# A change to a kernel

A Trainium2 kernel in raw Bass. Each change is traced through the code before it is run; then its result is given, and at the end why.

## The inputs

From the reference program:

~~~python
kernel_name = 'mk_adaln_d1_jaxref_r8_b235f4'
_drawn_inputs = setup_inputs
def setup_inputs(seed: int=0):
    np.random.seed(seed)
    _w = jnp.asarray
    def _L0_attn_setup():
        import jax, jax.numpy as jnp
        import numpy as np
        DIM = 128
        HEADS = 16
        DIM_HEAD = 64
        key = jax.random.key(seed)
        ks = jax.random.split(key, 6)
        inner = HEADS * DIM_HEAD
        s = lambda fan_in: 1.0 / np.sqrt(fan_in)
        return {'x': jax.random.normal(ks[0], (4, 512, DIM), dtype=jnp.float32), 'W_qkv': jax.random.normal(ks[1], (DIM, inner * 3), dtype=jnp.float32) * s(DIM), 'W_f': jax.random.normal(ks[2], (DIM_HEAD, DIM_HEAD), dtype=jnp.float32) * s(DIM_HEAD), 'b_f': jax.random.normal(ks[3], (DIM_HEAD,), dtype=jnp.float32) * 0.01, 'W_out': jax.random.normal(ks[4], (inner, DIM), dtype=jnp.float32) * s(inner), 'b_out': jax.random.normal(ks[5], (DIM,), dtype=jnp.float32) * 0.01}
    _L0_attn_in = _L0_attn_setup()
    def _L0_ffn_setup():
        import jax, jax.numpy as jnp
        import numpy as np
        D_MODEL = 128
        D_FFN = 256
        N_EXPERTS = 8
        TOP_K = 2
        B, S = (2, 256)
        LN_EPS = 1e-05
        key = jax.random.key(seed)
        ks = jax.random.split(key, 6)
        scale = 0.02
        x = jax.random.normal(ks[0], (B, S, D_MODEL), dtype=jnp.float32)
        w_router = jax.random.normal(ks[1], (N_EXPERTS, D_MODEL), dtype=jnp.float32) * scale
        w_gate = jax.random.normal(ks[2], (N_EXPERTS, D_FFN, D_MODEL), dtype=jnp.float32) * scale
        w_up = jax.random.normal(ks[3], (N_EXPERTS, D_FFN, D_MODEL), dtype=jnp.float32) * scale
        w_down = jax.random.normal(ks[4], (N_EXPERTS, D_MODEL, D_FFN), dtype=jnp.float32) * scale
        ln_gamma = jnp.ones((D_MODEL,), dtype=jnp.float32)
        ln_beta = jnp.zeros((D_MODEL,), dtype=jnp.float32)
        return {'x': x, 'w_router': w_router, 'w_gate': w_gate, 'w_up': w_up, 'w_down': w_down, 'ln_gamma': ln_gamma, 'ln_beta': ln_beta}
    _L0_ffn_in = _L0_ffn_setup()
    _L0_c = _w((lambda *s: np.random.randn(*s).astype(np.float32) * 0.05)(4, 128))
    _L0_wmod = _w((lambda *s: np.random.randn(*s).astype(np.float32) * 0.05)(128, 6 * 128) * 128 ** (-0.5))
    _d = {'L0_attn_x': _L0_attn_in['x'], 'L0_attn_W_qkv': _L0_attn_in['W_qkv'], 'L0_attn_W_f': _L0_attn_in['W_f'], 'L0_attn_b_f': _L0_attn_in['b_f'], 'L0_attn_W_out': _L0_attn_in['W_out'], 'L0_attn_b_out': _L0_attn_in['b_out'], 'L0_ffn_w_router': _L0_ffn_in['w_router'], 'L0_ffn_w_gate': _L0_ffn_in['w_gate'], 'L0_ffn_w_up': _L0_ffn_in['w_up'], 'L0_ffn_w_down': _L0_ffn_in['w_down'], 'L0_ffn_ln_gamma': _L0_ffn_in['ln_gamma'], 'L0_ffn_ln_beta': _L0_ffn_in['ln_beta'], 'L0_c': _L0_c, 'L0_wmod': _L0_wmod}
    _x0 = _d['L0_attn_x']
    _d['L0_attn_x'] = jax.random.normal(jax.random.fold_in(jax.random.key(seed), 1), (4, 1024, 128), dtype=_x0.dtype)
    del _x0
    return _d
def setup_inputs(seed=0):
    import zlib
    import numpy as np
    out = dict(_drawn_inputs(seed))
    spreads = {'L0_ffn_ln_gamma': (1.0, 0.2), 'L0_ffn_ln_beta': (0.0, 0.324)}
    factors = {'L0_attn_W_f': 3.586, 'L0_attn_b_f': 8.0, 'L0_attn_b_out': 4.715}
    for name, (base, spread) in spreads.items():
        noise = np.random.default_rng([zlib.crc32(name.encode()), seed]).standard_normal(out[name].shape)
        drawn = base * np.exp(spread * noise) if base else spread * noise
        out[name] = jnp.asarray(drawn.astype(out[name].dtype))
    for name, factor in factors.items():
        out[name] = (out[name] * factor).astype(out[name].dtype)
    return out
~~~

## The kernel

This version passes the check below. Parts that the changes do not touch are left out, as marked.

~~~python
from contextlib import ExitStack
import concourse.bass as bass
from concourse import mybir
ALU = mybir.AluOpType
ACT = mybir.ActivationFunctionType
F32 = mybir.dt.float32
F32R = mybir.dt.float32r
BF16 = mybir.dt.bfloat16
U32 = mybir.dt.uint32
AX_X = mybir.AxisListType.X
P = 128
def build_block(nc, x, wqkv, wf, bf, wout, bout, wrouter, wgate, wup, wdown, gamma, beta, cond, wmod, out):
    B, N, C = x.shape
    D = wf.shape[0]
    INNER = wout.shape[0]
    H = INNER // D
    E, F, _ = wgate.shape
    T = N // P
    G = T // 4
    NJ = INNER // P
    S = (2 * N + E * (P - 1)) // P
    NQ = (S + 3) // 4
    EPS = 1e-5
    BIG = 3.0e38
    assert C == P and D == 64 and H == 2 * NJ and F == 2 * P and T == 8 and E == 8 and G == 2
    ctx = ExitStack()
    with ctx:
# ... lines 28 to 31 left out
        ident = sb("ident", [P, P])
# ... lines 33 to 35 left out
        sel = sb("sel", [P, NJ, P], F32R)
        head_mask = sb("head_mask", [P, NJ, H])
        iota_e = sb("iota_e", [P, T, E])
        step128 = sb("step128", [P, E, T])
        before = sb("before", [P, E, E])
        iota_s = sb("iota_s", [P, S, E])
        neg_half = sb("neg_half", [P, T])
        nothing = sb("nothing", [P, 1])
        wqk_hi = sb("wqk_hi", [P, 2, INNER], F32R)
        wqk_lo = sb("wqk_lo", [P, 2, INNER], F32R)
        vo = sb("vo", [P, H, P])
# ... lines 47 to 57 left out
        q_act = sb("q_act", [P, G, NJ, 4 * P])
        flat = q_act[:, :, :, :].rearrange("p g j n -> p (g j n)")
# ... lines 60 to 62 left out
        hs = sb("hs", [P, S, P])
        y_sb = hs
# ... lines 65 to 81 left out
        ks_bd = sb("ks_bd", [P, NJ, H])
        m_sb = sb("m_sb", [P, NJ, P])
        norm_sb = sb("norm_sb", [H, 4 * P])
        recip_in = sb("recip_in", [P, 4, H])
        recip = sb("recip", [P, 4, 2 * 32])
        r_parts = sb("r_parts", [P, G, 4 * P], F32R)
        c_b = gt_sb[:, 0:B * P].rearrange("p (b c) -> p b c", c=P)
        qn = arena_a[:, 0:INNER].rearrange("p (a n) -> p a n", a=2)
        at_sb = arena_a[:, INNER:2 * INNER].rearrange("p (a n) -> p a n", a=2)
# ... lines 91 to 93 left out
        x2 = arena_t[:, INNER:2 * INNER].rearrange("p (t c) -> p t c", c=P)
# ... lines 95 to 117 left out
        passed = sb("passed", [P, S, E])
        owner = sb("owner", [P, S])
        owner_i = sb("owner_i", [P, 2, S], U32)
# ... lines 121 to 138 left out
        hs_end = flat[:, 4096:4096 + S * P].rearrange("p (s c) -> p s c", c=P)
        bank = [ctx.enter_context(nc.psum_tensor(f"bank{i}", [P, 512], F32)) for i in range(8)]
        rows_in = nc.dram_tensor("rows_in", [S * P, P], F32, kind="Internal").ap()
        rows_out = nc.dram_tensor("rows_out", [S * P, P], F32, kind="Internal").ap()
# ... lines 143 to 152 left out
        names = """x_in x_used var1 rstd1 var2 rstd2 var3 rstd3 h_ready w_ready ht_full ht_act ht_dve k_full k_biased k_relu
            g_done k_added q_full q_ready gt_copied ksum_full ks_ready m_full m_copied norm_full norm_copied normt_full
            r_ready rt_full r_hi r_lo rb_full qn_ready out_done at_copied att_full ga_ready x2_ready h2_ready h2t_full
            h2t_copied logit_full gap_ready tanh_done picks_ready rank_full owner_ready route_ready scattered ft_full
            ft_hi ft_lo gu_full silu_done hid_ready hidt_full hidt_copied y_full y_copied y_stored y1_weighed y_taken
            res_ready stored""".split()
        sm = {n: sem(n) for n in names}
# ... lines 160 to 165 left out
        def quad(q):
            return range(4 * q, min(4 * q + 4, S))
        block = ctx.enter_context(nc.Block())
        @block.sync
        def _(sp):
# ... lines 171 to 184 left out
            for row, src in ((bf_row, bf), (gamma_row, gamma), (beta_row, beta)):
                sp.dma_start(row[:, :], src.partition_broadcast(P)).then_inc(in_rows, 16)
            sp.dma_start(bout_col[:, :], bout.rearrange("(e a) -> e a", a=1)).then_inc(in_rows, 16)
            sp.wait_ge(zeroed, 3)
            sp.dma_start(rows_in.rearrange("(s p) c -> p s c", p=P), hs[:, :, :]).then_inc(sm["stored"], 16)
# ... lines 190 to 200 left out
            def store_rows(b):
                for q in range(NQ):
                    n = len(quad(q))
                    sp.wait_ge(sm["y_copied"], b * S + 4 * q + n)
# ... lines 205 to 214 left out
            def step(b, prev):
                sp.wait_ge(sm["x2_ready"], prev * G + G)
                load_x(b + 1)
                load_rows(prev, hs)
# ... lines 219 to 228 left out
            load_rows(B - 2, hs)
# ... lines 230 to 238 left out
        def _(pool):
# ... lines 240 to 248 left out
            pool.memset(hs[:, :, :], 0.0).then_inc(zeroed, 1)
            pool.memset(ident[:, :], 0.0)
# ... lines 251 to 260 left out
            select(ident[:, :], ALU.not_equal, 1.0, 0, [[-1, P]], 1)
            select(lower_bf[:, :], ALU.is_gt, 0.0, 0, [[1, P]], -1)
            sel_v = sel_f[:, :, :].rearrange("p j (s e) -> p j s e", s=2)
            for base in (0, -32):
                select(sel_v, ALU.not_equal, 1.0, base, [[-2, NJ], [-1, 2], [0, D]], 1)
            for s in range(2):
                select(head_mask[s * D:(s + 1) * D, :, :], ALU.not_equal, 1.0, -s, [[-2, NJ], [1, H]], 0)
# ... lines 268 to 272 left out
            link(pool.iota(iota_s[:, :, :], [[1, S], [0, E]], base=0, channel_multiplier=0,
                           allow_small_or_imprecise_dtypes=True))
            pool.memset(ones_col[:, :], 1.0).then_inc(const_ready, 1)
            pool.wait_ge(sm["stored"], 16)
            def rsqrt(k, b):
                _, _, var_e, rstd = norm_of[k]
                pool.wait_ge(sm[f"var{k}"], b + 1)
                pool.tensor_tensor(rstd[:, :], var_e[:, :], neg_half[:, :], ALU.pow).then_inc(sm[f"rstd{k}"], 1)
            def hold(name, value):
# ... lines 282 to 291 stand in the diff
                        pool.wait_ge(sm["k_added"], b * (T - 1) + t - 1)
                    pool.tensor_tensor(k_sum[:, :], kf[:, 0, :] if t == 1 else k_sum[:, :], kf[:, t % 2, :],
                                       ALU.add).then_inc(sm["k_added"], 1)
            def scatter(b, end=0):
                if not (isinstance(b, int) and b == 0):
                    pool.wait_ge(held, 2 * B - 3 if end else b * 2)
                hold("route_ready", b + 1)
                for t in range(T):
                    for k in range(2):
                        at = slots_i[:, end, k * T + t:k * T + t + 1]
                        pool.indirect_dma_start(out=rows_in, out_offset=bass.IndirectOffsetOnAxis(at, 0),
                                                in_=h2[:, t, :], in_offset=None).then_inc(sm["scattered"], 16)
            def gather(b, end=0):
                pool.wait_ge(held, 2 * B - 1 if end else (2 * B - 2 if isinstance(b, int) else b * 2 + 1))
                hold("y_stored", b * (16 * NQ) + 16 * NQ)
                for t in range(T):
                    for k, y_k in enumerate((y1, y2)):
                        at = slots_i[:, end, k * T + t:k * T + t + 1]
# ... lines 310 to 312 left out
            rsqrt(1, 0)
            sum_keys(0)
            rsqrt(1, 1)
            sum_keys(1, 0)
            scatter(0)
            with pool.Fori(1, B - 1) as b:
                rsqrt(1, b + 1)
                gather(b - 1)
                sum_keys(b + 1, b, b - 1)
                scatter(b)
            rsqrt(2, B - 1)
# ... lines 324 to 330 stand in the diff
        def _(act):
            act.dma_start(c_nat[:, :], cond).then_inc(in_cond, 16)
            act.dma_start(wmod_sb[:, :], wmod).then_inc(in_cond, 16)
            act.dma_start(wr_nat[:, :], wrouter).then_inc(in_cond, 16)
            job = [0]
            def evac(dst):
                act.wait_ge(su_full, job[0] + 1)
                src = bank[job[0] % 8][:, 0:512]
                act.activation(dst, src, ACT.Copy).then_inc(su_act, 1)
                job[0] += 1
            act.wait_ge(su_full, 1)
            act.activation(wr_t[:, :], bank[0][:, 0:E], ACT.Copy)
            act.activation(c_t[:, :], bank[0][:, 16:16 + B], ACT.Silu).then_inc(su_act, 1)
            act.wait_ge(su_act, 1)
            for b in range(B):
                act.activation(c_b[:, b, :], c_t[:, b:b + 1].to_broadcast([P, P]), ACT.Copy).then_inc(c_wide, 1)
            job[0] = 1
            act.wait_ge(su_full, 2)
            act.activation(ga_col[:, :, 0], bank[1][:, 0:B], ACT.Copy).then_inc(su_act, 1)
# ... lines 350 to 352 left out
            for k in range(2 * B):
                half = mod[:, (k // 2) * 768 + (k % 2) * 384:(k // 2) * 768 + (k % 2) * 384 + 384]
                act.wait_ge(su_full, job[0] + 1)
                act.activation(half, bank[job[0] % 8][:, 0:384], ACT.Copy).then_inc(su_act, 1)
# ... lines 357 to 365 left out
            def transposed(b):
                for g in range(G):
                    act.wait_ge(sm["ht_full"], b * G + g + 1)
                    act.activation(ht_hi[:, g * 512:g * 512 + 512], bank[g][:, :], ACT.Copy).then_inc(sm["ht_act"], 1)
            def keys(b, routed=None):
                for i in range(2 * T):
                    act.wait_ge(sm["k_biased"], b * 2 * T + i + 1)
                    half = kf[:, (i // 2) % 2, (i % 2) * 512:(i % 2) * 512 + 512]
                    act.activation(half, half, ACT.Relu).then_inc(sm["k_relu"], 1)
                    if routed is not None and i == 2 * 4 + 1:
                        tokens_copied(routed)
                    if routed is not None and i == 2 * 6 + 1:
                        gap_tanh(routed)
            def tokens_copied(b):
                for g in range(G):
                    act.wait_ge(sm["h2t_full"], b * G + g + 1)
                    act.activation(h2t[:, g * 512:g * 512 + 512], bank[6 + g][:, :], ACT.Copy
                                   ).then_inc(sm["h2t_copied"], 1)
            def gap_tanh(b):
                act.wait_ge(sm["gap_ready"], b + 1)
                act.activation(th[:, :], gap[:, :], ACT.Tanh, scale=0.5).then_inc(sm["tanh_done"], 1)
            def q_relu(b, g):
                for j in range(NJ):
                    i = NJ * g + j
                    act.wait_ge(sm["q_full"], b * G * NJ + i + 1)
                    act.activation(q_act[:, g, j, :], bank[Z[i % 3]][:, :], ACT.Relu, bias=bf_col[:, 0:1]
# ... lines 392 to 398 stand in the diff
            def queries(b, combined=None):
                act.wait_ge(sm["g_done"], b * T + T)
                if combined is not None:
                    act.wait_ge(sm["res_ready"], combined + 1)
                for k in range(2):
                    act.activation(gt_sb[:, k * 512:k * 512 + 512], bank[2 + k][:, :], ACT.Copy
                                   ).then_inc(sm["gt_copied"], 1)
                q_relu(b, 0)
                for k in range(4):
                    act.wait_ge(sm["m_full"], b * 4 + k + 1)
                    mb = bank[MB[k]][:, :].rearrange("p (a s d) -> p a s d", a=2, s=2)
                    act.activation(m_sb[0:D, 2 * k:2 * k + 2, :], mb[0:D, :, 0, :], ACT.Copy)
                    act.activation(m_sb[D:P, 2 * k:2 * k + 2, :], mb[D:P, :, 1, :], ACT.Copy
                                   ).then_inc(sm["m_copied"], 1)
# ... lines 413 to 420 stand in the diff
                    if q >= 2:
                        act.wait_ge(sm["gu_full"], b * S + 4 * q - 4)
                    act.activation(hst_hi[:, q % 2, 0:w], bank[FT][:, 0:w], ACT.Copy).then_inc(sm["ft_hi"], 1)
                fhi(0)
                for i in range(S + 1):
                    if i < S:
                        if i % 4 == 0 and i // 4 + 1 < NQ:
                            fhi(i // 4 + 1)
                        act.wait_ge(sm["gu_full"], b * S + i + 1)
                        if i >= 2:
                            act.wait_ge(sm["hid_ready"], b * S + i - 1)
                        act.activation(gate[:, i % 2, :], bank[i % 2][:, 0:F], ACT.Silu).then_inc(sm["silu_done"], 1)
                    if i >= 1:
                        act.wait_ge(sm["hidt_full"], b * S + i)
                        if i >= 3:
# ... lines 436 to 441 stand in the diff
                        gap_tanh(routed)
                    if combined is not None and i == 12:
                        for g in range(G):
                            weigh(combined, g)
            def weigh(b, g, end=0):
                act.wait_ge(sm["w_ready"], b + 1)
                act.wait_ge(gathered[g], b * (16 * T) + 16 * T)
                for t in range(4 * g, 4 * g + 4):
# ... lines 450 to 478 stand in the diff
            act.wait_ge(sm["res_ready"], B - 1)
            for g in range(G):
                weigh(B - 1, g, 1)
        @block.vector
        def _(dve):
            n = [0]
            def link(ins):
# ... lines 486 to 492 left out
            def statistics(k, src):
                stats, mv, var_e, _ = norm_of[k]
                for t in range(T):
                    ins = dve.bn_stats(stats[:, t, :], src[:, t, :])
# ... lines 497 to 501 left out
            def normalise(k, b, dst, src):
                _, mv, _, rstd = norm_of[k]
                dve.wait_ge(sm[f"rstd{k}"], b + 1)
                for t in range(T):
                    ins = dve.tensor_scalar(dst[:, t, :], src[:, t, :], mv[:, t, 0:1], rstd[:, t:t + 1],
# ... lines 507 to 509 left out
            dve.tensor_copy(sel[:, :, :], sel_f[:, :, :]).then_inc(sel_ready, 1)
# ... lines 511 to 542 left out
            dve.memset(r_parts[:, :, :].bitcast(F32), 0.0)
# ... lines 544 to 551 left out
            def h_rest(b):
                for g in range(G):
                    dve.wait_ge(sm["ht_act"], b * G + g + 1)
                    o = g * 512
                    dve.tensor_tensor(ht_lo[:, o:o + 512], bank[g][:, :], ht_hi[:, o:o + 512].bitcast(F32),
                                      ALU.subtract).then_inc(sm["ht_dve"], 1)
            def wide(ap, k=E):
                return ap.unsqueeze(2).to_broadcast([P, ap.shape[1], k])
            def picks(b):
                dve.wait_ge(sm["logit_full"], b + 1)
                link(dve.tensor_copy(logit[:, :, :], bank[5][:, 0:T * E].rearrange("p (t e) -> p t e", e=E)))
                for top, pick in ((top1, pick1), (top2, pick2)):
# ... lines 564 to 569 left out
                    if top is top1:
# ... lines 571 to 575 left out
            def route(b, end=0):
# ... lines 577 to 589 left out
                dve.tensor_copy(slots_i[:, end, :], slots[:, :]).then_inc(sm["route_ready"], 1)
                link(dve.tensor_tensor(tile1[:, :], tile0[:, :], n_tiles[:, :], ALU.add))
                link(dve.tensor_tensor(passed[:, :, :], tile1[:, :].unsqueeze(1).to_broadcast([P, S, E]),
                                       iota_s[:, :, :], ALU.is_le))
                link(dve.tensor_reduce(owner[:, :], passed[:, :, :], AX_X, ALU.add))
                dve.tensor_scalar(owner_i[:, end, :], owner[:, :], float(E - 1), None, ALU.min
                                  ).then_inc(sm["owner_ready"], 1)
                dve.wait_ge(sm["tanh_done"], b + 1)
                dve.tensor_scalar(w2[:, end, :], th[:, :], 0.5, 0.5, ALU.mult, ALU.add)
                dve.tensor_scalar(w1[:, end, :], th[:, :], -0.5, 0.5, ALU.mult, ALU.add).then_inc(sm["w_ready"], 1)
            def norm2(b, part, src=x2):
                if part == 0:
                    dve.wait_ge(sm["x2_ready"], b * G + G)
                    statistics(2, src)
                else:
                    link(normalise(2, b, h2, src))
                    link(dve.tensor_tensor(h2[:, :, :], h2[:, :, :], modrow(b, 4), ALU.mult))
                    dve.tensor_tensor(h2[:, :, :], h2[:, :, :], modrow(b, 3), ALU.add).then_inc(sm["h2_ready"], 1)
            def keys(b, routed=None, combined=None):
# ... lines 609 to 614 stand in the diff
                        dve.wait_ge(sm["k_added"], b * (T - 1) + max(1, t - 2))
                    dst = kf[:, t % 2, (i % 2) * 512:(i % 2) * 512 + 512]
                    dve.tensor_tensor(dst.rearrange("p (h d) -> p h d", d=D),
                                      bank[Z[i % 3]][:, :].rearrange("p (h d) -> p h d", d=D), bias, ALU.add
                                      ).then_inc(sm["k_biased"], 1)
                    if i % 2 and routed is not None:
                        if t == 0:
                            norm2(routed, 0)
                        elif t == 1:
                            norm2(routed, 1)
                        elif t == 5:
                            picks(routed)
# ... lines 627 to 633 stand in the diff
                        elif t == 6:
                            finish(combined)
            def queries(b):
                link(dve.tensor_copy(ga_now[:, :], ga_col[:, :, :].rearrange("p b k -> p (b k)")[:, bass.ds(b * 2, 2)]))
                dve.wait_ge(sm["ksum_full"], b + 1)
                dve.tensor_tensor(ks_bd[:, :, :], head_mask[:, :, :],
                                  bank[5][:, 0:NJ].unsqueeze(2).to_broadcast([P, NJ, H]), ALU.mult
                                  ).then_inc(sm["ks_ready"], 1)
            def recips(b, g):
                dve.wait_ge(sm["normt_full"], b * G + g + 1)
                link(dve.tensor_scalar(recip_in[:, :, :],
                                       bank[6 + g][:, 0:4 * H].rearrange("p (t h) -> p t h", h=H),
                                       1e-6, None, ALU.add))
                link(dve.reciprocal(recip[:, :, 0:H], recip_in[:, :, :]))
                dve.tensor_copy(recip[:, :, 32:32 + H], recip[:, :, 0:H]).then_inc(sm["r_ready"], 1)
            def recips_rest(b, g):
# ... lines 650 to 656 stand in the diff
                    dve.tensor_tensor(hst_lo[:, q % 2, 0:w], bank[FT][:, 0:w],
                                      hst_hi[:, q % 2, 0:w].bitcast(F32), ALU.subtract).then_inc(sm["ft_lo"], 1)
                flo(0)
                for i in range(S + 2):
                    if i < S:
                        if i % 4 == 0 and i // 4 + 1 < NQ:
                            flo(i // 4 + 1)
                        dve.wait_ge(sm["silu_done"], b * S + i + 1)
                        if i >= 2:
                            dve.wait_ge(sm["hidt_full"], b * S + i - 1)
                        dve.tensor_tensor(hid[:, i % 2, :], bank[i % 2][:, F:2 * F], gate[:, i % 2, :], ALU.mult
                                          ).then_inc(sm["hid_ready"], 1)
                    if i >= 2:
                        dve.wait_ge(sm["y_full"], b * S + i - 1)
# ... lines 671 to 677 stand in the diff
                            norm2(routed, 0, x2_end)
                        elif i == 2:
                            norm2(routed, 1, x2_end)
                        elif i == 10:
                            picks(routed)
                        elif i == 14:
                            route(routed, 1)
                    if combined is not None:
                        if i == 12:
                            weigh(combined)
                            statistics(3, y)
                        elif i == 14:
                            normalise_y(combined)
                            finish(combined)
            def onto_x2(b, src):
                dve.wait_ge(sm["stored"], b * 16 + 16)
                dve.tensor_tensor(res[:, :, :], src[:, :, :], modrow(b, 5), ALU.add)
            def weigh(b, end=0, halves=range(G)):
                dve.wait_ge(sm["w_ready"], b + 1)
                for g in halves:
                    dve.wait_ge(sm["y1_weighed"], b * G + g + 1)
                    dve.wait_ge(gathered[g], b * (16 * T) + 16 * T)
# ... lines 700 to 724 stand in the diff
                    dve.tensor_tensor(dst[:, 4 * g:4 * g + 4, :],
                                      bank[6 + g][:, :].rearrange("p (t c) -> p t c", c=P),
                                      x_sb[:, 4 * g:4 * g + 4, :], ALU.add).then_inc(sm["x2_ready"], 1)
            h_rest(0)
            keys(0)
# ... lines 730 to 738 stand in the diff
            with dve.Fori(1, B - 1) as b:
                dve.sem_clear(dve_chain)
# ... lines 741 to 750 stand in the diff
            dve.sem_clear(dve_chain)
            n[0] = 0
# ... lines 753 to 758 stand in the diff
            weigh(B - 1, 1)
            statistics(3, y)
            normalise_y(B - 1)
            finish(B - 1)
        @block.tensor
        def _(pe):
            job = [0]
# ... lines 766 to 777 left out
            pe.transpose(bk[:, 0:E], wr_nat[:, :], ident[0:E, 0:E])
            pe.transpose(bk[:, 16:16 + B], c_nat[:, :], ident[0:B, 0:B]).then_inc(su_full, 1)
# ... lines 780 to 783 left out
            for k in range(6):
                bk = take()
                for i in range(4):
                    o = (4 * k + i) * P
                    ins = pe.transpose(bk[:, i * P:(i + 1) * P], wqkv_nat[:, o:o + P], ident[:, :])
# ... lines 789 to 811 left out
            for e in range(E):
                splits.append(job[0])
                bk = take()
                for i in range(4):
                    src = (wg_nat, wu_nat)[i // 2][:, 2 * e + i % 2, :]
                    ins = pe.transpose(bk[:, i * P:(i + 1) * P], src, ident[:, :])
                ins.then_inc(su_full, 1)
            pe.wait_ge(in_down, 16)
            for k in range(4):
                bk = take()
                for i in range(4):
                    e, f = 2 * k + i // 2, i % 2
                    ins = pe.transpose(bk[:, i * P:(i + 1) * P], wd_nat[:, e, f * P:(f + 1) * P], ident[:, :])
# ... lines 825 to 832 left out
            def transposes(b, ready, src, full, banks):
                pe.wait_ge(sm[ready], b + 1)
                for g in range(G):
                    for i in range(4):
                        ins = pe.transpose(bank[banks[g]][:, i * P:(i + 1) * P], src[:, 4 * g + i, :], ident[:, :])
                    ins.then_inc(sm[full], 1)
            def keys(b, routed=None):
                for t in range(T + 1):
# ... lines 841 to 848 left out
                    if routed is not None and t == 4:
                        transposes(routed, "h2_ready", h2, "h2t_full", (6, 7))
                    if routed is not None and t == 5:
                        logits(routed)
                    if routed is not None and t == 7:
# ... lines 854 to 876 left out
                ins.then_inc(sm["rank_full"], 1)
            def q_features(b, g):
                for j in range(NJ):
                    i = NJ * g + j
                    if i >= 3:
                        pe.wait_ge(sm["q_ready"], b * G * NJ + i - 2)
                    f, tok = slice(j * P, (j + 1) * P), slice(g * 512, g * 512 + 512)
                    product(bank[Z[i % 3]][:, :], wqk_hi[:, 0, f], wqk_lo[:, 0, f], ht_hi[:, tok], ht_lo[:, tok]
# ... lines 885 to 894 stand in the diff
                pe.wait_ge(sm["norm_copied"], b * G + g + 1)
                for i in range(4):
                    ins = pe.matmul(bank[6 + g][:, H * i:H * i + H], norm_sb[:, i * P:(i + 1) * P],
                                    ident[0:H, 0:H], start=True, stop=True)
                ins.then_inc(sm["normt_full"], 1)
            def recips_t(b, g):
                pe.wait_ge(sm["r_ready"], b * G + g + 1)
                pe.transpose(bank[6 + g][0:32, 0:P], recip[:, 0, 0:32], ident[:, :])
                for i in range(4):
                    ins = pe.transpose(bank[6 + g][0:64, i * P:(i + 1) * P], recip[:, i, :], ident[:, :])
                ins.then_inc(sm["rt_full"], 1)
            def queries(b, routed=None):
                q_features(b, 0)
                if routed is not None:
                    pe.wait_ge(sm["route_ready"], routed + 1)
                pe.wait_ge(sm["k_added"], b * (T - 1) + T - 1)
                for j in range(NJ):
# ... lines 912 to 915 left out
                for k in range(4):
                    for i in range(2):
                        j = 2 * k + i
                        ins = pe.matmul(bank[MB[k]][:, i * 256:(i + 1) * 256], gt_sb[:, j * P:(j + 1) * P],
                                        vo[:, 2 * j:2 * j + 2, :], start=True, stop=True)
                    ins.then_inc(sm["m_full"], 1)
                q_features(b, 1)
# ... lines 923 to 946 stand in the diff
                        pe.wait_ge(sm["ft_lo"], b * NQ + q)
# ... lines 948 to 962 stand in the diff
                        tok = slice((i % 4) * P, (i % 4 + 1) * P)
# ... lines 964 to 969 stand in the diff
                        if k >= 1:
                            pe.wait_ge(sm["hidt_copied"], b * S + k)
                        for f in range(2):
                            ins = pe.transpose(bank[HT][:, f * P:(f + 1) * P],
                                               hid[:, k % 2, f * P:(f + 1) * P], ident[:, :])
                        ins.then_inc(sm["hidt_full"], 1)
                    if i >= 2:
                        k = i - 2
                        pe.wait_ge(sm["hidt_copied"], b * S + k + 1)
                        if k >= 1:
                            pe.wait_ge(sm["y_copied"], b * S + k)
                        for f in range(2):
# ... lines 982 to 987 stand in the diff
                        elif i == 9:
                            logits(routed)
# ... lines 990 to 1005 stand in the diff
            pe.wait_ge(sm["ht_dve"], G)
# ... lines 1007 to 1028 stand in the diff
        'L0_ffn_w_router', 'L0_ffn_w_gate', 'L0_ffn_w_up', 'L0_ffn_w_down', 'L0_ffn_ln_gamma', 'L0_ffn_ln_beta',
        'L0_c', 'L0_wmod']
def kernel(**inputs):
    import numpy as np
    import concourse.bacc as bacc
    from concourse import mybir as mb
    from concourse.bass_utils import run_bass_kernel_spmd
    nc = bacc.Bacc("TRN2", target_bir_lowering=False, num_devices=1)
# ... lines 1037 to 1046 left out
~~~

## The check

Each version is built for the chip and then run in the instruction-level simulator with its race detector on. The run must end, and the outputs must be finite and agree with the reference within bounds. A version can fail by a data race, a semaphore race, a deadlock, NaN or inf, wrong values, a read of memory that it has not written, or a refusal by the build. The simulator fills memory that was never written with NaN and refuses most reads of bytes that still belong to an earlier tile. The race detector takes semaphore waits and drains, with what follows from them, as order. Queue order serves between TensorE's matmuls and transposes, except in the row-tile case below; on another engine it does not order a compute instruction's write after an earlier compute instruction's read, whatever the distance. It also counts as data races, when nothing orders them, two engines on one PSUM bank and 32-partition quadrant, reads included; two matmuls from different row tiles of one tiling mode into one bank and quadrant; and two Pool instructions in which different Q7 cores both read or both write the same 16 partitions, the cores being counted from each operand's start partition. A wait on an engine's compute instruction covers its earlier compute instructions. Most reads of SBUF or PSUM bytes last written under another tensor's name are refused, padding included.

## Change 1, to the kernel above

~~~diff
--- before.py
+++ after.py
@@ -282,10 +282,10 @@
                 pool.wait_ge(sm[name], value)
                 pool.tensor_tensor(nothing[:, :], nothing[:, :], nothing[:, :], ALU.add).then_inc(held, 1)
             def sum_keys(b, routed=None, combined=None):
+                if routed is not None:
+                    rsqrt(2, routed)
                 for t in range(1, T):
-                    if t == 2 and routed is not None:
-                        rsqrt(2, routed)
-                    if t == 5 and combined is not None:
+                    if t == 4 and combined is not None:
                         rsqrt(3, combined)
                     pool.wait_ge(sm["k_relu"], b * 2 * T + 2 * t + 2)
                     if t >= 2:
@@ -324,7 +324,7 @@
             scatter(B - 1, 1)
             gather(B - 2)
             rsqrt(3, B - 2)
-            pool.wait_ge(sm["y_taken"], B - 1)
+            pool.wait_ge(sm["y_taken"], (B - 1) * G)
             gather(B - 1, 1)
             rsqrt(3, B - 1)
         @block.scalar
@@ -392,7 +392,9 @@
                                    ).then_inc(sm["q_ready"], 1)
             def norms(b, g):
                 act.wait_ge(sm["norm_full"], b * G + g + 1)
-                act.activation(norm_sb[:, :], bank[5][0:H, :], ACT.Copy).then_inc(sm["norm_copied"], 1)
+                if g:
+                    act.wait_ge(sm["normt_full"], b * G + g)
+                act.activation(norm_sb[:, :], bank[5 - g][0:H, :], ACT.Copy).then_inc(sm["norm_copied"], 1)
             def recips(b, g):
                 act.wait_ge(sm["rt_full"], b * G + g + 1)
                 act.activation(r_parts[0:64, g, :], bank[6 + g][0:64, :], ACT.Copy).then_inc(sm["r_hi"], 1)
@@ -413,8 +415,7 @@
                 q_relu(b, 1)
                 norms(b, 0)
                 norms(b, 1)
-                recips(b, 0)
-            def experts(b, routed=None, combined=None):
+            def experts(b, during=None, routed=None, combined=None):
                 def fhi(q):
                     w = len(quad(q)) * P
                     act.wait_ge(sm["ft_full"], b * NQ + q + 1)
@@ -436,6 +437,8 @@
                             act.wait_ge(sm["y_full"], b * S + i - 2)
                         act.activation(hid_t[:, (i - 1) % 2, :], bank[HT][:, 0:F], ACT.Copy
                                        ).then_inc(sm["hidt_copied"], 1)
+                    if during is not None and i in (1, 4):
+                        recips(during, i // 4)
                     if routed is not None and i == 8:
                         tokens_copied(routed)
                     if routed is not None and i == 15:
@@ -450,29 +453,31 @@
                     ins = act.activation(y[:, t, :], y1[:, t, :], ACT.Copy, scale=w1[:, end, t:t + 1])
                 ins.then_inc(sm["y1_weighed"], 1)
             def attended(b, scattered=None, gathered_b=None):
-                recips(b, 1)
                 if scattered is not None:
                     act.wait_ge(sm["scattered"], scattered * (32 * T) + 32 * T)
                 for g in range(G):
                     act.wait_ge(sm["out_done"], b * G * NJ + NJ * (g + 1))
                     act.activation(at_sb[:, g, :], bank[4 + g][:, :], ACT.Identity, scale=ga_now[:, 0:1],
                                    bias=ga_now[:, 1:2]).then_inc(sm["at_copied"], 1)
-                    if gathered_b is not None and g == 0:
-                        for half in range(G):
-                            weigh(gathered_b, half)
+                    if gathered_b is not None:
+                        weigh(gathered_b, g)
             transposed(0)
             keys(0)
             queries(0)
             transposed(1)
+            recips(0, 0)
+            recips(0, 1)
             attended(0)
             keys(1, 0)
             queries(1)
             with act.Fori(1, B - 1) as b:
                 transposed(b + 1)
-                experts(b - 1)
+                experts(b - 1, during=b)
                 attended(b, b - 1, b - 1)
                 keys(b + 1, b)
                 queries(b + 1, b - 1)
+            recips(B - 1, 0)
+            recips(B - 1, 1)
             attended(B - 1, scattered=B - 2)
             experts(B - 2, routed=B - 1)
             experts(B - 1, combined=B - 2)
@@ -609,6 +614,8 @@
                 bias = bf_row[:, :].unsqueeze(1).to_broadcast([P, 512 // D, D])
                 for i in range(2 * T):
                     t = i // 2
+                    if combined is not None and i == 1:
+                        weigh(combined, halves=(1,))
                     dve.wait_ge(sm["k_full"], b * 2 * T + i + 1)
                     if i % 2 == 0 and t >= 2:
                         dve.wait_ge(sm["g_done"], b * T + t - 1)
@@ -627,7 +634,7 @@
                         elif t == T - 1:
                             route(routed)
                     if i % 2 and combined is not None:
-                        if t == 3:
+                        if t == 2:
                             statistics(3, y)
                         elif t == 4:
                             normalise_y(combined)
@@ -650,7 +657,7 @@
                 dve.wait_ge(sm["r_hi"], b * G + g + 1)
                 dve.tensor_tensor(r_parts[32:64, g, :], bank[6 + g][32:64, :], r_parts[32:64, g, :].bitcast(F32),
                                   ALU.subtract).then_inc(sm["r_lo"], 1)
-            def experts(b, src=x2, end=0, routed=None, combined=None):
+            def experts(b, src=x2, end=0, during=None, routed=None, combined=None):
                 def flo(q):
                     w = len(quad(q)) * P
                     dve.wait_ge(sm["ft_hi"], b * NQ + q + 1)
@@ -671,7 +678,14 @@
                         if end and i == 2:
                             dve.wait_ge(sm["y_stored"], b * (16 * NQ))
                         dve.tensor_copy(y_sb[:, i - 2, :], bank[YB][:, 0:P]).then_inc(sm["y_copied"], 1)
-                    if i == (20 if end else 4):
+                    if during is not None:
+                        if i == 1:
+                            recips_rest(during, 0)
+                        elif i == 2:
+                            recips(during, 1)
+                        elif i == 4:
+                            recips_rest(during, 1)
+                    if i == (20 if end else 6):
                         onto_x2(b, src)
                     if routed is not None:
                         if i == 0:
@@ -700,25 +714,24 @@
                     for t in range(4 * g, 4 * g + 4):
                         ins = dve.scalar_tensor_tensor(y[:, t, :], y2[:, t, :], w2[:, end, t:t + 1], y[:, t, :],
                                                        ALU.mult, ALU.add)
-                ins.then_inc(sm["y_taken"], 1)
-                dve.wait_ge(sm["y_taken"], b + 1)
+                    ins.then_inc(sm["y_taken"], 1)
+                    dve.wait_ge(sm["y_taken"], b * G + g + 1)
             def normalise_y(b):
                 link(normalise(3, b, y, y))
                 link(dve.tensor_tensor(y[:, :, :], y[:, :, :], modrow(b, 2), ALU.mult))
             def finish(b):
                 dve.tensor_tensor(res[:, :, :], y[:, :, :], res[:, :, :], ALU.add).then_inc(sm["res_ready"], 1)
             def attended(b, dst=x2, combined=None, end=False):
-                recips_rest(b, 1)
                 for g in range(G):
                     for j in range(NJ):
                         i = NJ * g + j
+                        if combined is not None and i == 13:
+                            weigh(combined, halves=(0,))
                         dve.wait_ge(sm["rb_full"], b * G * NJ + i + 1)
                         if i >= 2:
                             dve.wait_ge(sm["out_done"], b * G * NJ + i - 1)
                         dve.tensor_tensor(qn[:, i % 2, :], bank[2 + i % 2][:, :], q_act[:, g, j, :], ALU.mult
                                           ).then_inc(sm["qn_ready"], 1)
-                if combined is not None:
-                    weigh(combined)
                 dve.wait_ge(sm["x_in"], 32 * B if end else b * 32 + 48)
                 for g in range(G):
                     dve.wait_ge(sm["att_full"], b * G + g + 1)
@@ -730,9 +743,10 @@
             queries(0)
             norm1(1)
             recips(0, 0)
+            h_rest(1)
             recips_rest(0, 0)
-            h_rest(1)
             recips(0, 1)
+            recips_rest(0, 1)
             attended(0)
             keys(1, routed=0)
             queries(1)
@@ -741,10 +755,8 @@
                 n[0] = 0
                 norm1(b + 1)
                 recips(b, 0)
-                recips_rest(b, 0)
                 h_rest(b + 1)
-                recips(b, 1)
-                experts(b - 1)
+                experts(b - 1, during=b)
                 attended(b, combined=b - 1)
                 keys(b + 1, routed=b, combined=b - 1)
                 queries(b + 1)
@@ -753,6 +765,7 @@
             recips(B - 1, 0)
             recips_rest(B - 1, 0)
             recips(B - 1, 1)
+            recips_rest(B - 1, 1)
             attended(B - 1, dst=x2_end, end=True)
             experts(B - 2, routed=B - 1)
             experts(B - 1, src=x2_end, end=1, combined=B - 2)
@@ -885,10 +898,11 @@
                             ).then_inc(sm["q_full"], 1)
             def norms(b, g):
                 if g:
-                    pe.wait_ge(sm["norm_copied"], b * G + g)
+                    pe.wait_ge(sm["q_ready"], b * G * NJ + 2 * NJ)
                 for j in range(NJ):
-                    pe.wait_ge(sm["q_ready"], b * G * NJ + NJ * g + j + 1)
-                    ins = pe.matmul(bank[5][0:H, :], ks_bd[:, j, :], q_act[:, g, j, :], start=j == 0,
+                    if g == 0:
+                        pe.wait_ge(sm["q_ready"], b * G * NJ + j + 1)
+                    ins = pe.matmul(bank[5 - g][0:H, :], ks_bd[:, j, :], q_act[:, g, j, :], start=j == 0,
                                     stop=j == NJ - 1)
                 ins.then_inc(sm["norm_full"], 1)
             def norms_t(b, g):
@@ -923,24 +937,31 @@
                 pe.wait_ge(sm["ks_ready"], b + 1)
                 pe.wait_ge(sm["m_copied"], b * 4 + 4)
                 norms(b, 0)
+                norms(b, 1)
                 norms_t(b, 0)
-                norms(b, 1)
-                recips_t(b, 0)
-            def attend(b, g, between=None):
-                pe.wait_ge(sm["r_lo"], b * G + g + 1)
-                for j in range(NJ + 1):
-                    if j < NJ:
-                        i = NJ * g + j
+            def attend(b):
+                for i in range(G * NJ + 1):
+                    if i < G * NJ:
+                        if i % NJ == 0:
+                            pe.wait_ge(sm["r_lo"], b * G + i // NJ + 1)
                         if i >= 2:
                             pe.wait_ge(sm["qn_ready"], b * G * NJ + i - 1)
-                        pe.matmul(bank[2 + i % 2][:, :], sel[:, j, :], r_parts[:, g, :], start=True, stop=True
-                                  ).then_inc(sm["rb_full"], 1)
-                    if j >= 1:
-                        i = NJ * g + j - 1
-                        pe.wait_ge(sm["qn_ready"], b * G * NJ + i + 1)
-                        pe.matmul(bank[4 + g][:, :], m_sb[:, j - 1, :], qn[:, i % 2, :], start=j == 1,
-                                  stop=j == NJ).then_inc(sm["out_done"], 1)
-            def experts(b, src=hs, end=0, routed=None):
+                        pe.matmul(bank[2 + i % 2][:, :], sel[:, i % NJ, :], r_parts[:, i // NJ, :], start=True,
+                                  stop=True).then_inc(sm["rb_full"], 1)
+                    if i >= 1:
+                        g, j = divmod(i - 1, NJ)
+                        pe.wait_ge(sm["qn_ready"], b * G * NJ + i)
+                        pe.matmul(bank[4 + g][:, :], m_sb[:, j, :], qn[:, (i - 1) % 2, :], start=j == 0,
+                                  stop=j == NJ - 1).then_inc(sm["out_done"], 1)
+                for g in range(G):
+                    pe.wait_ge(sm["at_copied"], b * G + g + 1)
+                    for i in range(4):
+                        ins = pe.transpose(bank[6 + g][:, i * P:(i + 1) * P], at_sb[:, g, i * P:(i + 1) * P],
+                                           ident[:, :])
+                    ins.then_inc(sm["att_full"], 1)
+            def experts(b, src=hs, end=0, during=None, routed=None):
+                def owner_of(i):
+                    return pe.value_load(owner_i[0:1, end, i:i + 1], min_val=0, max_val=E - 1)
                 def tokens_t(q):
                     pe.wait_ge(hs_in[q], b * 16 + 16)
                     if q >= 1:
@@ -948,15 +969,16 @@
                     for i, s in enumerate(quad(q)):
                         ins = pe.transpose(bank[FT][:, i * P:(i + 1) * P], src[:, s, :], ident[:, :])
                     ins.then_inc(sm["ft_full"], 1)
+                pe.wait_ge(sm["owner_ready"], b + 1)
                 tokens_t(0)
-                pe.wait_ge(sm["owner_ready"], b + 1)
-                expert = {}
+                expert = {0: owner_of(0)}
+                if during is not None:
+                    pe.wait_ge(sm["ht_dve"], during * G + 2 * G)
                 for i in range(S + 2):
                     if i < S:
                         if i % 4 == 0 and i // 4 + 1 < NQ:
                             pe.wait_ge(sm["ft_lo"], b * NQ + i // 4 + 1)
                             tokens_t(i // 4 + 1)
-                        expert[i] = pe.value_load(owner_i[0:1, end, i:i + 1], min_val=0, max_val=E - 1)
                         pe.wait_ge(sm["ft_lo"], b * NQ + i // 4 + 1)
                         if i >= 2:
                             pe.wait_ge(sm["hid_ready"], b * S + i - 1)
@@ -964,6 +986,8 @@
                         cols = bass.ds(expert[i] * (2 * F), 2 * F)
                         product(bank[i % 2][:, :], hst_hi[:, (i // 4) % 2, tok], hst_lo[:, (i // 4) % 2, tok],
                                 wgu_hi[:, cols], wgu_lo[:, cols]).then_inc(sm["gu_full"], 1)
+                        if i + 1 < S:
+                            expert[i + 1] = owner_of(i + 1)
                     if 1 <= i <= S:
                         k = i - 1
                         pe.wait_ge(sm["hid_ready"], b * S + k + 1)
@@ -982,6 +1006,13 @@
                             ins = pe.matmul(bank[YB][:, 0:P], hid_t[:, k % 2, f * P:(f + 1) * P],
                                             wd[:, bass.ds(expert[k] * (2 * P) + f * P, P)], start=f == 0, stop=f == 1)
                         ins.then_inc(sm["y_full"], 1)
+                    if during is not None:
+                        if i == 1:
+                            recips_t(during, 0)
+                        elif i == 2:
+                            norms_t(during, 1)
+                        elif i == 4:
+                            recips_t(during, 1)
                     if routed is not None:
                         if i == 7:
                             transposes(routed, "h2_ready", h2, "h2t_full", (6, 7))
@@ -990,16 +1021,10 @@
                         elif i == 13:
                             ranks(routed)
                 pe.wait_ge(sm["y_copied"], b * S + S)
-            def attended(b):
+            def reciprocals(b):
+                recips_t(b, 0)
+                norms_t(b, 1)
                 recips_t(b, 1)
-                attend(b, 0)
-                attend(b, 1)
-                for g in range(G):
-                    pe.wait_ge(sm["at_copied"], b * G + g + 1)
-                    for i in range(4):
-                        ins = pe.transpose(bank[6 + g][:, i * P:(i + 1) * P], at_sb[:, g, i * P:(i + 1) * P],
-                                           ident[:, :])
-                    ins.then_inc(sm["att_full"], 1)
             def next_tokens(b):
                 transposes(b, "h_ready", h_sb, "ht_full", (0, 1))
             next_tokens(0)
@@ -1007,22 +1032,19 @@
             keys(0)
             queries(0)
             next_tokens(1)
-            norms_t(0, 1)
-            attended(0)
+            reciprocals(0)
+            attend(0)
             pe.wait_ge(sm["ht_dve"], 2 * G)
             keys(1, 0)
             queries(1, 0)
             with pe.Fori(1, B - 1) as b:
                 next_tokens(b + 1)
-                norms_t(b, 1)
-                pe.wait_ge(sm["ht_dve"], b * G + 2 * G)
-                pe.wait_ge(sm["r_ready"], b * G + G)
-                experts(b - 1)
-                attended(b)
+                experts(b - 1, during=b)
+                attend(b)
                 keys(b + 1, b)
                 queries(b + 1, b)
-            norms_t(B - 1, 1)
-            attended(B - 1)
+            reciprocals(B - 1)
+            attend(B - 1)
             experts(B - 2, routed=B - 1)
             experts(B - 1, src=hs_end, end=1)
 _INS = ['L0_attn_x', 'L0_attn_W_qkv', 'L0_attn_W_f', 'L0_attn_b_f', 'L0_attn_W_out', 'L0_attn_b_out',
~~~

### Trace

1. Hunks in order.
 - Pool `sum_keys`: `rsqrt(2)` moves to the head and `rsqrt(3)` from t=5 to t=4. The `y_taken` wait becomes (B-1)*G.
 - ACT: `norms` reads `bank[5 - g]` and waits `normt_full` for g=1. `recips` moves into `experts(during)` at i=1 and 4, or right before `attended(0)` and `attended(B - 1)`. `weigh` is called per half.
 - DVE: `weigh` is split into half 0 at attended i=13 and half 1 at keys i=1. `statistics(3)` moves to t=2. Recips run inside experts at i=1, 2, 4. `onto_x2` moves from 4 to 6. `y_taken` increments per half.
 - PE: norms go to banks 5 and 4, and `norms_t(b, 0)` follows both. `attend` becomes one loop of 17 trips. `owner_of` loads one trip ahead. `tokens_t(0)` comes before the `ht_dve` wait. Recips are inside experts.

2. Pool order. Can `rsqrt(2, routed)` at the head block the keys? It waits `var2`, which DVE raises in `norm2(routed, 0)` at t=0. DVE reaches that with no `k_added` requirement of the current batch beyond the unseen t=0 lines. DVE `norm2(…, 1)` at t=1 needs only rstd2. `rsqrt(3)` at t=4 needs var3 from DVE at i=5. DVE then needs k_added value max(1, t-2), which at t=4 is 2, and Pool gives 3 before its t=4. `normalise_y` at i=9 needs rstd3. Pool reaches that rsqrt after its t=3, which needs k_relu 8, the relu of i=7. No cycle.

3. `y_taken` with B=4. The loop b=1,2 combines batches 0 and 1, giving values 2 and 4. `experts(B - 1, combined=B - 2)` gives 6. The Pool wait is (B-1)*G = 6, equal. The self wait is `b * G + g + 1`: batch 1 gives 3 then 4, in issue order. Pool's gather of the next batch in the loop follows `rsqrt(3)` of the previous one, whose var3 follows both weighs, so the weighs' reads of y1 and y2 are over.

4. Split weigh. ACT `weigh(gathered_b, 0)` follows `out_done` b*16+8. DVE waits `y1_weighed` (b-1)*2+1 at i=13. PE's out_done number 8 comes at its i=8, needing `qn_ready` 8, which DVE gave at its i=7. ACT's half 1 follows out_done 16, needing only DVE's 16 products. DVE half 1 waits in keys i=1, and ACT reaches it before its own keys. No cycle. `statistics(3, y)` at i=5 follows both `y_taken` waits. The placement of y, y1 and y2 is left out. Half of y1/y2 now lives past the x2 writes, and nothing printed says whether they alias.

5. Norms banks. PE norms(b,1) writes bank 4 after `q_ready` b*16+16, so every ACT read of the feature banks is over, whichever three they are; `m_copied` b*4+4 covers the m banks. ACT norms(b,0) may read bank 5 while PE writes bank 4: different banks. `norm_sb` is rewritten after `normt_full` b*2+1, when PE has read half 0. PE's `norms_t(b, 0)` waits norm_copied b*2+1, and ACT gives it after q_relu(b,1). PE's norms 1 needs only q_ready. No cycle.

6. Recips inside experts, b=1.
 - PE i=1 raises rt_full 3 after the hidt of trip 0. ACT i=1 copies hidden 0 and then waits rt_full 3. DVE i=1 produces hid 1 and then waits r_hi 3.
 - PE i=2 needs hid_ready for k=1, already produced. It raises y_full, then norms_t(1,1) (norm_copied 4). DVE i=2 copies y and then waits normt_full 4.
 - PE i=4 needs hid_ready 4 (DVE i=3), hidt_copied 3 (ACT i=3) and y_copied 2 (DVE i=3). It then needs r_ready 4 from DVE i=2.
 - ACT i=4 needs the hidt of k=3, which PE gives before its recips_t. DVE i=4 needs y_full 3 and r_hi 4. All close.
 - `recip` is rewritten at DVE i=2, after recips_rest(0) waited r_hi, itself after rt_full, so PE has read it.

7. Prologue and epilogue. ACT `transposed(1)` comes before `recips(0, 0)`, and DVE does `recips(0,0)`, `h_rest(1)`, `recips_rest`. PE issues next_tokens(1) first. h_rest waits ht_act, which ACT gives without recips. The end has the same order without h_rest.

8. Hoisted `tokens_t(0)`. It writes `bank[FT]` before `ht_dve` is waited. What may still be read? Banks 0 and 1 by transposed and h_rest, bank 6 by DVE recips(b,0), and bank 4 by ACT norms(b,1), since PE no longer waits `norm_copied` 2b+2 before experts. h_ready, hs_in and owner_ready do not follow that ACT copy. The definition of FT is left out. Experts use banks 0 and 1 for gu, recips hold 6 and 7, and DVE `picks` reads bank 5 beside the routed experts, so FT, HT and YB are most likely 2, 3 and 4 in some order.
 For HT and YB the question closes: their first writes follow `ht_dve` (b+2)*G, which follows ht_act, and ACT's transposed(b+1) is after its norms(b,1). For FT it closes if FT is 2 or 3, and is a bank race if FT is 4. The printed lines do not settle it.

9. `attend` merged. At i=8, rb reads r_parts half 1 after r_lo b*2+2. The product for job i-1 waits qn_ready b*16+i, and qn slot (i-1)%2 matches DVE's i%2. At i=9, g,j = divmod(8,8) = (1,0), start on bank 5; at i=16 it is (1,7), stop. Bank 4's last readers: the norm copy was waited by norms_t(b,1), and the experts' readers by y_copied S, ft_lo and hidt_copied. The bank 6 transposes follow r_lo and at_copied.

10. `owner_of`: S=23, so `i + 1 < S` loads 0..22, each once. expert[k] is used at k+2. The owner_ready wait precedes the first load. `experts` for the last batch uses end=1 as before.

11. `onto_x2` at 6 or 20 stays inside range(25). In the loop it still precedes attended's x2 writes. In the tail, res of batch 2 is formed at 6 of experts(2), finished at 14 of experts(3), and rewritten at 20 after `stored`.

12. Weighing. Counts, bank reuse and cross-engine order close in the printed lines. The riskiest new access is the early FT transpose against ACT's bank 4 read. The `ht_dve` wait closes it for HT and YB, and for FT only a number other than 4 does. A second open point is the longer life of the gathered rows. The forecast is a pass, with a data race as the main alternative.

Verdict before the run: it passes the check (chance of passing: 70 in 100).

### Result

The version passed the check.

## Why change 1 passed

A near version failed with a data race:

~~~text
PsumBankConflict: PSUM bank conflict (core 0): PE WRITE(bank4) and the earlier Activation READ(bank4) both use PSUM bank 4, partitions 0-31, and nothing orders them: the earlier instruction is Activation instruction #87 and engine PE is only synchronized with Activation instructions through #85.
Prior Instruction I-841 : ACT Activation wait:S[q_full]>=15 out=[dt.float32@q_act_set+7168:[[8192, 128], [1, 512]]] in=[dt.float32@bank4_set:[[512, 128], [1, 512]], dt.float32@bf_col_set:[[1, 128], [1, 1]], 1, 0] func=ActivationFunctionType.Relu  update:S[q_ready]++1
[cut]
~~~

From that version to this one:

~~~diff
--- before.py
+++ after.py
@@ -898,6 +898,9 @@
                             ).then_inc(sm["q_full"], 1)
             def norms(b, g):
+                if g:
+                    pe.wait_ge(sm["q_ready"], b * G * NJ + 2 * NJ)
                 for j in range(NJ):
-                    pe.wait_ge(sm["q_ready"], b * G * NJ + NJ * g + j + 1)
+                    if g == 0:
+                        pe.wait_ge(sm["q_ready"], b * G * NJ + j + 1)
                     ins = pe.matmul(bank[5 - g][0:H, :], ks_bd[:, j, :], q_act[:, g, j, :], start=j == 0,
                                     stop=j == NJ - 1)
~~~

`norms(b, 1)` now writes `bank[5 - g]`, bank 4, instead of bank 5. Bank 4 is also one of the three feature banks `Z`. The near version's message names the pair: an Activation Relu waiting `q_full` 15 reads bank 4, and a PE write to bank 4 follows. That Relu is job i=14, since `q_act` offset 7168 is 4096+6*512, so g=1, j=6.

In the near version PE's first matmul for g=1 waited only `NJ * g + j + 1` = 9 at b=0. PE already knew 13 from `q_features` at i=15, which waits `i - 2`. Job 12 is thus Activation #85, as the message says, and job 14 is #87, unordered.

This version waits `b * G * NJ + 2 * NJ` = 16 before any g=1 matmul. That covers every feature read, and it also orders the `q_act` data that the removed per-j waits covered. Before change 1 both halves used bank 5, with `norm_copied` between them, so no norm write met bank 4.

The deciding rule, two engines on one PSUM bank and quadrant unordered, is in the message and in the Trainium skill's PSUM page, which reports a hardware error for it. Neither version's chip behaviour was run.

The trace in hindsight. The forecast was right. Step 5 decided it: norms(b,1) writes bank 4 after `q_ready` b*16+16, so all feature reads are over. Step 12 named the early FT transpose as the riskiest access, while the near version shows that the step 5 wait carried the weight. Step 8 rested on the left-out definition of FT and guessed banks 2, 3 and 4; step 4 left the placement of y, y1 and y2 open. The pass shows that the checker found no race at either place, but does not reveal the bank number or layout.

To carry over. When an accumulation moves to another PSUM bank, find that bank's last readers on other engines and check that the wait before the first matmul counts all of them, not only the producer of that matmul's operand.
